# A change to a kernel

A Trainium2 kernel in raw Bass. Each change is traced through the code before it is run; then its result is given, and at the end why.

## The inputs

The reference program's inputs, by name, type and shape:

~~~text
x: float32 [16, 56, 128]
ctx_1024: float32 [16, 1500, 128]
L0_xattn_Wq: float32 [128, 128]
L0_xattn_bq: float32 [128]
L0_xattn_Wk: float32 [128, 128]
L0_xattn_bk: float32 [128]
L0_xattn_Wv: float32 [128, 128]
L0_xattn_bv: float32 [128]
L0_xattn_Wo: float32 [128, 128]
L0_ffn_w_gate: float32 [384, 128]
L0_ffn_w_up: float32 [384, 128]
L0_ffn_w_down: float32 [128, 384]
L1_xattn_Wq: float32 [128, 128]
L1_xattn_Wk: float32 [128, 128]
L1_xattn_Wv: float32 [128, 128]
L1_xattn_gru_wih: float32 [384, 128]
L1_xattn_gru_whh: float32 [384, 128]
L1_xattn_gru_bih: float32 [384]
L1_xattn_gru_bhh: float32 [384]
L1_xattn_slot_norm_w: float32 [128]
L1_xattn_input_norm_w: float32 [128]
L1_ffn_Wg: float32 [8, 128, 512]
L1_ffn_Wu: float32 [8, 128, 512]
L1_ffn_Wd: float32 [8, 512, 128]
~~~

## The kernel

This version passes the check below. Parts that the changes do not touch are left out, as marked.

~~~python
from contextlib import ExitStack
import numpy as np
import concourse.bass as bass
from concourse import mybir
F32 = mybir.dt.float32
F16 = mybir.dt.float16
I32 = mybir.dt.int32
ALU = mybir.AluOpType
ACT = mybir.ActivationFunctionType
AX = mybir.AxisListType
D = 128
BATCH = 16
TOK = 56
T = BATCH * TOK
HALF = T // 2
# ... lines 16 to 21 left out
HEADS, HD = 16, 8
GROUPS = 4
GH = HEADS // GROUPS
GR = GH * HD
# ... lines 26 to 37 left out
MAGIC = 1.5 * 2.0 ** 23
# ... lines 39 to 44 left out
FFN0 = 384
F0 = FFN0 // 128
WBLOCK = 32
# ... lines 48 to 58 left out
def wait(engine, semaphore, value):
    if isinstance(value, int) and value <= 0:
        return
    engine.wait_ge(semaphore, value)
# ... lines 63 to 70 left out
def build(nc, dram, out):
    with ExitStack() as ctx:
        def sbuf(name, shape, dt=F32, stack=ctx):
            return stack.enter_context(nc.sbuf_tensor(name, shape, dt))
        def sem(name):
            return ctx.enter_context(nc.semaphore(name))
        ps = ctx.enter_context(nc.psum_tensor("ps", [128, 8, 512], F32))
# ... lines 78 to 84 stand in the diff
        ctx_hi, ctx_lo = (t[:, 0:BATCH * CTX].rearrange("p (b c) -> p b c", b=BATCH) for t in (ctx_hi_flat, ctx_lo_flat))
        eps_ln = sbuf("eps_ln", [128, 1])
# ... lines 87 to 93 left out
        w0T = sbuf("w0T", [128, 9, 128])
        ident32 = sbuf("ident32", [128, 128])
        sa = ExitStack()
        w0_scale = sbuf("w0_scale", [128, 3 * FFN0 // WBLOCK], stack=sa)
        w0_inv = sbuf("w0_inv", [128, 3 * FFN0 // WBLOCK], stack=sa)
        woT = sbuf("woT", [128, 128], stack=sa)
        wk_hi = sbuf("wk_hi", [128, 128], F16, stack=sa)
# ... lines 101 to 107 stand in the diff
        slot_mask = sbuf("slot_mask", [3 * GR, GH], stack=sa)
        ident = sbuf("ident", [128, 128], F16, stack=sa)
        ctx32 = sbuf("ctx32", [128, CTX], stack=sa)
        rows_in = sbuf("rows_in", [128, NCH * D], stack=sa)
        k_hi = [sbuf(f"k_hi{p}", [128, CTX], F16, stack=sa) for p in range(2)]
# ... lines 113 to 116 left out
        q_rep = sbuf("q_rep", [3 * GR, GROUPS, T], F16, stack=sa)
        q_hi = sbuf("q_hi", [128, T], F16, stack=sa)
        v_aug = [sbuf(f"v_aug{p}", [128, NCH, GROUPS, VAUG], stack=sa) for p in range(2)]
        probs = [sbuf(f"probs{p}", [128, COLS], stack=sa) for p in range(RING_P)]
        out_raw = sbuf("out_raw", [128, GH, BATCH, TOK], stack=sa)
# ... lines 122 to 130 stand in the diff
        rows_sq = rows_in[0:CH].rearrange("p (c d) -> p c d", c=NCH)
        pick_sum = sbuf("pick_sum", [128, GH, 128], stack=sa)
        block_mask = sbuf("block_mask", [128, GH], stack=sa)
        neg_max = [ps[:, MAXB + p, 504:504 + MAXT] for p in range(2)]
        neg_pair = sbuf("neg_pair", [128, MAXT, 2], F16, stack=sa)
        sa.close()
        ROW = NCH * (D + 1)
        row_tiles = sbuf("row_tiles", [128, (RESIDENT + STREAMED) * ROW])
# ... lines 139 to 154 left out
        half_b = sbuf("half_b", [128, 2])
        to_query = sbuf("to_query", [128, 128])
# ... lines 157 to 165 stand in the diff
        q_unit = sbuf("q_unit", [128, 5], stack=sb)
        q_step_up = sbuf("q_step_up", [128, 5], stack=sb)
        sb.close()
        sc = ExitStack()
        query_hi = sbuf("query_hi", [128, T], F16, stack=sc)
# ... lines 171 to 207 left out
        first_params, k_params, params = sem("first_params"), sem("k_params"), sem("params")
# ... lines 209 to 211 left out
        magic_ready, constants = sem("magic_ready"), sem("constants")
        ready = sem("ready")
# ... lines 214 to 220 stand in the diff
        v_ready, v_done = sem("v_ready"), sem("v_done")
        max_ready, max_done = sem("max_ready"), sem("max_done")
# ... lines 223 to 231 left out
        late_moments, late_powers, late_norm = sem("late_moments"), sem("late_powers"), sem("late_norm")
        w0_step, w0_divided, w0_rounded, w0_turned, w0_done = sem("w0_step"), sem("w0_divided"), sem("w0_rounded"), sem("w0_turned"), sem("w0_done")
        later_params = sem("later_params")
# ... lines 235 to 241 stand in the diff
        f_ready, f_copied, sig_done, down_ready, x2_done = sem("f_ready"), sem("f_copied"), sem("sig_done"), sem("down_ready"), sem("x2_done")
        merged_ready, merged, weighted = sem("merged_ready"), sem("merged"), sem("weighted")
        c_scores, c_maxed, c_biased, c_exped, c_summed, c_inverted, c_weighted, c_attended = (
            sem("c_" + n) for n in ("scores", "maxed", "biased", "exped", "summed", "inverted", "weighted", "attended"))
        u_ready, u_den_done, u_inv_done, u_rows_done, u_turned, u_copied = (
            sem("u_" + n) for n in ("ready", "den_done", "inv_done", "rows_done", "turned", "copied"))
# ... lines 248 to 252 left out
        first_sd, first_inv, first_spread, first_slots, first_ready, first_hi, first_done = (
            sem("first_" + n) for n in ("sd", "inv", "spread", "slots", "ready", "hi", "done"))
# ... lines 255 to 297 left out
            return it * (BATCH - RESIDENT) + b - RESIDENT
        def rows_of(n):
# ... lines 300 to 305 stand in the diff
        FIRST_LATE = GATHERED * TOK
        WIDE = [HALF, AT_ONCE * TOK // 2, HALF, HALF]
        SPREAD = [(3, 4), (3, OUTB), (3, 4), (3, 4)]
        def late(k):
            return slice(FIRST_LATE + TOK * k, FIRST_LATE + TOK * (k + 1))
        NORMS = [(xT[:], probs[0][:], probs[1][:], normed)] + 3 * [(xT[:], centred_b, squared_b, stream[:])]
# ... lines 312 to 328 left out
        def blocks(t):
            return t[:].unsqueeze(2).to_broadcast([128, 3 * FFN0 // WBLOCK, WBLOCK])
        def by_batches(engine, first, last, body):
            with engine.Fori(0, (last - first) // 2) as turn:
                b = turn * 2 + first
                body(b, first % 2)
                body(b + 1, (first + 1) % 2)
# ... lines 336 to 343 stand in the diff
        LATER = 16 * len(later_list)
        @block.sync
        def _(sp):
            def load(b, p):
                wait(sp, ctx_split, b)
                sp.dma_start(ctx32[:], dram["ctxT"][b]).then_inc(ctx_loaded[p], 16)
            def load_rows(b):
                wait(sp, row_sq_done, b)
                sp.dma_start(rows_sq, dram["ctx_rows"][b]).then_inc(rows_in_loaded, 16)
            def stack(b, p):
                wait(sp, k_hi_done, NK * (b + 1))
                wait(sp, k_lo_done, NK * (b + 1))
                wait(sp, scores_ready, NCH * (b - 1))
                for g in range(GROUPS):
                    rows = slice(GR * g, GR * (g + 1))
                    for r, src in ((0, k_hi[p]), (1, k_lo), (2, k_hi[p])):
                        sp.dma_start(kstack[p][GR * r:GR * (r + 1), g, :], src[rows, :]).then_inc(stack_loaded[p], 16)
            for dst, name in first_list:
                sp.dma_start(dst, dram[name]).then_inc(first_params, 16)
            load(0, 0)
            for dst, name in k_list:
                sp.dma_start(dst, dram[name]).then_inc(k_params, 16)
            for dst, name in param_list:
                sp.dma_start(dst, dram[name]).then_inc(params, 16)
            load(1, 1)
            load_rows(0)
# ... lines 370 to 383 stand in the diff
            for g in range(GROUPS):
                for i in range(GH):
                    total, to = (GR * g + at for at in sum_rows(i))
# ... lines 387 to 392 stand in the diff
                sp.dma_start(ctx_rows_all[:, rows_of(n)], dram["ctx_rows_wide"][n % BATCH]).then_inc(rows_loaded[rows_of(n)], 16)
            for b in range(RESIDENT):
                slot_rows(b)
            sp.wait_ge(x2_done, 2)
            streamed = [n for n in range(UNITS_C) if n % BATCH >= RESIDENT]
            for i, n in enumerate(streamed):
                if i >= STREAMED:
                    sp.wait_ge(u_ready, streamed[i - STREAMED] // 2 + 1)
                slot_rows(n)
            sp.wait_ge(c_scores, UNITS_C)
            for e in range(EXPERTS):
                wait(sp, w1_lo_done, e - 1)
                for at, size, name in ((0, FFN1, "wg1"), (FFN1, FFN1, "wu1"), (2 * FFN1, F1 * D, "wd1")):
                    dst = w1_f32[e % 2][:, at:at + size]
                    if name == "wd1":
                        dst = dst.rearrange("p (f d) -> p f d", f=F1)
                    sp.dma_start(dst, dram[name][e]).then_inc(w1_loaded[e % 2], 16)
            sp.wait_ge(x4_done, 2)
            sp.dma_start(out, xT[:]).then_inc(stored, 16)
            sp.wait_ge(stored, 16)
        @block.gpsimd
        def _(pool):
            def split(b, p):
                if not (isinstance(b, int) and b < 2):
                    pool.wait_ge(ctx_loaded[p], landed(b, p, 1))
                    nc.gpsimd.tensor_copy(ctx_hi[:, b, :], ctx32[:]).then_inc(ctx_split_hi, 1)
                pool.wait_ge(ctx_split_hi, b + 1)
                nc.gpsimd.tensor_tensor(ctx_lo[:, b, :], ctx32[:], ctx_hi[:, b, :], ALU.subtract).then_inc(ctx_split, 1)
            def plain_queries(b, p):
                wait(pool, max_ready, UNITS * (b - 1))
                nc.gpsimd.tensor_tensor(
                    qdiag[p][:].rearrange("p (h t) -> p h t", h=HEADS),
                    q_hi[:, bass.ts(b, TOK)].unsqueeze(1).to_broadcast([128, HEADS, TOK]),
                    head_mask[:].unsqueeze(2).to_broadcast([128, HEADS, TOK]), ALU.mult).then_inc(qdiag_built, 1)
            def stacked_queries(b, p):
                wait(pool, scores_ready, NCH * (b - 1))
                rows = 3 * GR
                for g in range(GROUPS):
                    last = nc.gpsimd.tensor_tensor(
                        qstack[p][0:rows, GW * g:GW * (g + 1)].rearrange("p (s t) -> p s t", s=GH),
                        q_rep[:, g, bass.ts(b, TOK)].unsqueeze(1).to_broadcast([rows, GH, TOK]),
                        slot_mask[:].unsqueeze(2).to_broadcast([rows, GH, TOK]), ALU.mult)
                last.then_inc(q_built, 1)
            def row_squares(b):
                pool.wait_ge(rows_in_loaded, 16 * (b + 1))
                nc.gpsimd.tensor_tensor(rows_sq, rows_sq, rows_sq, ALU.mult).then_inc(rows_step, 1)
                for i in range(FOLDS):
                    half = D >> (i + 1)
                    pool.wait_ge(rows_step, FOLDS * b + i + 1)
                    a, z = rows_sq[:, :, 0:half], rows_sq[:, :, half:2 * half]
                    if i < FOLDS - 1:
                        nc.gpsimd.tensor_tensor(a, a, z, ALU.add).then_inc(rows_step, 1)
# ... lines 445 to 473 stand in the diff
                if k != ATTEND_SLOT:
                    return
# ... lines 476 to 480 left out
                nc.gpsimd.tensor_tensor(c_prob[n % PROBS], c_prob[n % PROBS],
                                        c_weight[n % 2][:].unsqueeze(2).to_broadcast([CH, NCH, TOK]), ALU.mult).then_inc(c_attended, 1)
            def inverse_root(g):
# ... lines 484 to 488 left out
                nc.gpsimd.tensor_scalar(rs_a[:], rs_a[:], -0.5, 1.5, ALU.mult, ALU.add).then_inc(r_step, 1)
# ... lines 490 to 511 left out
        def _(act):
# ... lines 513 to 516 left out
            def layernorm_sd(n, after_squares=None):
                _, centred, squared, _ = NORMS[n]
                wide = WIDE[n]
                for h in range(2):
                    act.wait_ge(ln_centred, 2 * n + h + 1)
                    nc.scalar.activation(squared[:, bass.ts(h, wide)], centred[:, bass.ts(h, wide)], ACT.Square).then_inc(ln_squared, 1)
                if after_squares:
                    after_squares()
                act.wait_ge(ln_var, n + 1)
                wait(act, ln_rstd, n)
                nc.scalar.activation(sd[:, 0:wide // 2], ps[:, 2, 0:wide // 2], ACT.Sqrt, bias=eps_ln[:]).then_inc(ln_sd, 1)
# ... lines 528 to 533 left out
            def k_high(b, p, j):
                act.wait_ge(k_ready, NK * b + j + 1)
                if not (isinstance(b, int) and b < 2):
                    wait(act, max_ready, UNITS * (b - 1))
                    wait(act, stack_loaded[p], landed(b - 2, p, STACK_DMAS))
                nc.scalar.activation(k_hi[p][:, bass.ts(j, KCOLS)], ps[:, MISC, 0:KCOLS], ACT.Identity,
                                     bias=bk_scaled[:]).then_inc(k_hi_done, 1)
            def v_evacuate(b, p, f):
                act.wait_ge(v_ready, NV * b + f + 1)
                wait(act, pv_done, WEIGHS * (b - 1))
                src = ps[0:CH, MISC, :].rearrange("p (n r) -> p n r", r=GR)
# ... lines 545 to 578 stand in the diff
                for c in range(NCH):
                    exp(b, c)
                    if c in KEYS_AT and KEYS_AT[c][0] <= batches:
                        later, j = KEYS_AT[c]
                        k_high(*others(b, p, later), j)
# ... lines 584 to 592 left out
            nc.scalar.activation(sd[:, 0:WIDE[1] // 2], ps[:, 2, 0:WIDE[1] // 2], ACT.Sqrt, bias=eps_ln[:]).then_inc(ln_sd, 1)
            act.wait_ge(late_moments, 2)
            nc.scalar.activation(late_sd, LATE(2), ACT.Sqrt, bias=eps_ln[:]).then_inc(late_powers, 1)
# ... lines 596 to 601 stand in the diff
            for i in range(2 * F0 * 2):
                act.wait_ge(f_ready, i + 1)
                dst = (up, gate)[i // (2 * F0)]
                nc.scalar.copy(dst[:, i % (2 * F0) // 2, bass.ts(i % 2, HALF)], ps[:, i % 6, 0:HALF]).then_inc(f_copied, 1)
            steps = [0]
            def magic_added(t, factor):
                nc.scalar.activation(t, t, ACT.Identity, bias=magic[:, 0:1], scale=factor).then_inc(act_step, 1)
                steps[0] += 1
                act.wait_ge(act_step, steps[0])
            def magic_removed(t, done):
                nc.scalar.activation(t, t, ACT.Identity, bias=magic[:, 1:2]).then_inc(done, 1)
# ... lines 613 to 618 left out
            nc.scalar.activation(sig[:, last, :], gate[:, last, :], ACT.Sigmoid, scale=q_scale[:, 2:3]).then_inc(sig_done, 1)
            for f in range(last):
                act.wait_ge(gate_rounded, f + 1)
                nc.scalar.activation(sig[:, f, :], gate[:, f, :], ACT.Sigmoid, scale=q_scale[:, 2:3]).then_inc(sig_done, 1)
            magic_added(up, q_inv[:, 1:2])
            magic_removed(up, up_rounded)
# ... lines 625 to 632 stand in the diff
                act.wait_ge(ln_centred, 4 + h + 1)
                nc.scalar.activation(squared[:, bass.ts(h, HALF)], centred[:, bass.ts(h, HALF)], ACT.Square).then_inc(ln_squared, 1)
            act.wait_ge(ln_var, 3)
            nc.scalar.activation(first_sd_rows, ps[:, 2, 0:GW], ACT.Sqrt, bias=eps_both[:], scale=1.0 + RMS_EPS).then_inc(first_sd, 1)
            act.wait_ge(ln_rstd, 2)
            nc.scalar.activation(sd[:], ps[:, 2, 0:GW], ACT.Sqrt, bias=eps_ln[:]).then_inc(ln_sd, 1)
            load_table(ACT.Exp)
            for h in range(2):
                act.wait_ge(first_ready, h + 1)
                nc.scalar.activation(query_hi[:, bass.ts(h, HALF)], ps[:, 6 + h, 0:HALF], ACT.Copy, scale=norm_w[:, 1:2]).then_inc(first_hi, 1)
            act.wait_ge(rms_inv_done, 2)
            act.wait_ge(merged, 1)
            def unit(n, k):
# ... lines 646 to 648 left out
                for c in range(NCH // SLOTS * k, NCH // SLOTS * (k + 1)):
                    last = nc.scalar.activation(c_prob[n % PROBS][:, c, :], ps[0:CH, 2 * (n % 2) + c // 6, bass.ts(c % 6, TOK)], ACT.Exp,
                                                bias=c_bias[n % 2][:, c:c + 1],
# ... lines 652 to 659 left out
            def gates(g):
                act.wait_ge(gates_ready, g + 1)
                wait(act, slots_done, g)
                for i in range(2):
                    last = nc.scalar.activation(tanh_rz[:, bass.ts(i, QT)], ps[:, TURN, bass.ts(i, QT)], ACT.Tanh,
                                                bias=half_b[:, i:i + 1], scale=0.5)
# ... lines 666 to 691 left out
        def _(dve):
            def layernorm(n, after_squares=None, after_roots=None):
                src, centred, _, dst = NORMS[n]
# ... lines 695 to 709 left out
            def k_low(b, p, j):
                dve.wait_ge(k_hi_done, NK * b + j + 1)
                if j == 0 and not (isinstance(b, int) and b == 0):
                    dve.wait_ge(stack_loaded[1 - p], landed(b - 1, 1 - p, STACK_DMAS))
                nc.vector.scalar_tensor_tensor(out=k_lo[:, bass.ts(j, KCOLS)], in0=ps[:, MISC, 0:KCOLS],
                                               scalar=bk_scaled[:], in1=k_hi[p][:, bass.ts(j, KCOLS)],
                                               op0=ALU.add, op1=ALU.subtract).then_inc(k_lo_done, 1)
# ... lines 717 to 741 left out
            nc.vector.memset(eps_rms[:], RMS_EPS).then_inc(ready, 1)
            nc.vector.memset(ctx_hi_flat[:, BATCH * CTX:], 0.0)
            nc.vector.memset(ctx_lo_flat[:, BATCH * CTX:], 0.0).then_inc(ready, 1)
            nc.vector.memset(magic[:, 0:1], MAGIC)
            nc.vector.memset(magic[:, 1:2], -MAGIC).then_inc(magic_ready, 1)
            nc.vector.memset(ps[:, OUTB, :], 0.0).then_inc(ready, 1)
            for p in range(2):
                nc.vector.memset(v_aug[p][:, :, :, HD:2 * HD], 1.0).then_inc(ready, 1)
            dve.wait_ge(first_params, 16 * len(first_list))
            def step(instruction, semaphore, value):
                instruction.then_inc(semaphore, 1)
                dve.wait_ge(semaphore, value)
            def split_weights():
# ... lines 755 to 757 left out
                nc.vector.tensor_scalar(bk_scaled[:], bias_qkv[:, 1:2], W_SCALE, None, ALU.mult)
                dve.wait_ge(wk_split, 2)
                nc.vector.scalar_tensor_tensor(out=wk_lo[:], in0=wkT, scalar=W_SCALE, in1=wk_hi[:], op0=ALU.mult, op1=ALU.subtract)
# ... lines 761 to 781 stand in the diff
                    shift_halves(0, 0)
            shift_rows(0, 0)
            k_low(1, 1, 0)
            maxima(1, 1, range(1))
            k_low(1, 1, 1)
# ... lines 787 to 816 left out
            def gathered_attention():
# ... lines 818 to 822 left out
                nc.vector.tensor_scalar(attended, attended, bias_qkv[:, 2:3], None, ALU.add).then_inc(attn_bias_done, 1)
            def late_attention(k):
# ... lines 825 to 827 left out
                nc.vector.reciprocal(late_sum[k], LATE(k)).then_inc(late_step, 1)
# ... lines 829 to 831 left out
                nc.vector.tensor_scalar(late_attended[k], late_attended[k], bias_qkv[:, 2:3], None, ALU.add).then_inc(late_ready, 1)
            def late_residual(k):
                dve.wait_ge(proj_ready, 3 + k)
                nc.vector.tensor_tensor(xT[:, late(k)], xT[:, late(k)], (ps[:, PROJ[0], 0:TOK], LATE(3))[k], ALU.add).then_inc(x1_done, 1)
            dve.wait_ge(ctx_split, BATCH)
            dve.wait_ge(out_done, GATHERED)
# ... lines 838 to 845 stand in the diff
                nc.vector.tensor_tensor(xT[:, at], xT[:, at], ps[:, PROJ[h], 0:FIRST_LATE // 2], ALU.add).then_inc(x1_done, 1)
            late_residual(0)
            for h in range(2):
                at = bass.ts(h, WIDE[1])
                dve.wait_ge(ln_mean, 3 + h)
                nc.vector.tensor_tensor(centred_b[:, at], xT[:, at], ps[:, PROJ[h], 0:WIDE[1]], ALU.subtract).then_inc(ln_centred, 1)
# ... lines 852 to 858 left out
            nc.vector.reciprocal(rstd[:, 0:WIDE[1] // 2], sd[:, 0:WIDE[1] // 2]).then_inc(ln_rstd, 1)
# ... lines 860 to 862 left out
            nc.vector.tensor_tensor(late_squared, late_centred, late_centred, ALU.mult).then_inc(late_powers, 1)
# ... lines 864 to 868 left out
            dve.wait_ge(late_powers, 2)
# ... lines 870 to 872 left out
            def row_norms():
                dve.wait_ge(rms_done, 1)
                nc.vector.reciprocal(rms_inv[:], row_sq[:]).then_inc(rms_inv_done, 1)
# ... lines 876 to 879 left out
            count = [0]
# ... lines 881 to 892 stand in the diff
                    chain(nc.vector.tensor_scalar(q_scale[:, k:k + 1], amax_all[:, k:k + 1], q_step_up[:, k:k + 1], 1e-12, ALU.mult, ALU.max))
                nc.vector.reciprocal(q_inv[:, k:k + 1], q_scale[:, k:k + 1]).then_inc(scale_done, 1)
                dve.wait_ge(scale_done, k + 1)
            def in_units_of(k, unit):
                nc.vector.tensor_scalar(q_unit[:, k:k + 1], q_inv[:, k:k + 1], unit, None, ALU.mult).then_inc(unit_done, 1)
                dve.wait_ge(unit_done, k - 2)
            def rounded(t, factor, done, value):
                chain(nc.vector.tensor_scalar(t, t, factor, MAGIC, ALU.mult, ALU.add))
# ... lines 901 to 914 stand in the diff
            dve.wait_ge(later_params, LATER)
            chain(nc.vector.tensor_tensor(half_b[:], gru_b[:, 0:2], gru_b[:, 3:5], ALU.add))
# ... lines 917 to 923 left out
            for i, f in enumerate((last, *range(last))):
                dve.wait_ge(sig_done, i + 1)
                if f == last:
                    dve.wait_ge(last_gate_rounded, 1)
# ... lines 928 to 934 stand in the diff
            chain(nc.vector.scalar_tensor_tensor(out=gate[:, 0:last, :], in0=gate[:, 0:last, :], scalar=MAGIC, in1=up[:, 0:last, :], op0=ALU.subtract, op1=ALU.mult))
            part_max(4, 0, gate[:, 0:last, :].rearrange("p f t -> p (f t)"))
            dve.wait_ge(gated_rounded, 1)
            chain(nc.vector.scalar_tensor_tensor(out=gate[:, last, :], in0=gate[:, last, :], scalar=MAGIC, in1=up[:, last, :], op0=ALU.subtract, op1=ALU.mult))
# ... lines 939 to 947 stand in the diff
                                               in1=xT[:, bass.ts(h, HALF)], op0=ALU.mult, op1=ALU.add).then_inc(x2_done, 1)
            dve.wait_ge(x2_done, 2)
            for h in range(2):
                at = bass.ts(h, HALF)
                dve.wait_ge(ln_mean, 4 + h + 1)
                nc.vector.tensor_tensor(centred_b[:, at], xT[:, at], ps[:, h, 0:HALF], ALU.subtract).then_inc(ln_centred, 1)
            dve.wait_ge(first_sd, 1)
            nc.vector.reciprocal(first_root, first_sd_rows).then_inc(first_inv, 1)
            dve.wait_ge(ln_sd, 3)
            nc.vector.reciprocal(rstd[:], sd[:]).then_inc(ln_rstd, 1)
            dve.wait_ge(ln_centred, 6)
            for h in range(2):
                at = bass.ts(h, HALF)
                dve.wait_ge(first_spread, h + 1)
                nc.vector.tensor_tensor(squared_b[:, at], centred_b[:, at], ps[:, FIRST_SPREAD + h, 0:HALF], ALU.mult).then_inc(first_slots, 1)
# ... lines 963 to 1083 left out
        def _(pe):
# ... lines 1085 to 1102 left out
            def keys(b, j):
                if j == 0:
                    wait(pe, ctx_split, b + 1)
                    wait(pe, v_done, NV * b)
                else:
                    pe.wait_ge(k_lo_done, NK * b + j)
                rhs_hi, rhs_lo = (t[:, b, bass.ts(j, KCOLS)] for t in (ctx_hi, ctx_lo))
                for i, (w, r) in enumerate(((wk_hi, rhs_hi), (wk_lo, rhs_hi), (wk_hi, rhs_lo))):
                    last = nc.tensor.matmul(ps[:, MISC, 0:KCOLS], w[:], r, start=(i == 0), stop=(i == 2))
                last.then_inc(k_ready, 1)
# ... lines 1113 to 1167 left out
            def first_keys():
                pe.wait_ge(constants, 1)
# ... lines 1170 to 1172 left out
            keys(0, 1)
            pe.wait_ge(ln_out, 2)
# ... lines 1175 to 1189 stand in the diff
                maxima(0, 0, first)
                if c in FIRST_VALUES:
                    values(0, FIRST_VALUES[c])
# ... lines 1193 to 1206 stand in the diff
            maxima(1, 1, range(1, UNITS_AHEAD))
            def main(b, p, batches=2, also=None):
# ... lines 1209 to 1274 left out
            pe.wait_ge(ln_rstd, 2)
            spread_wide(0)
# ... lines 1277 to 1296 stand in the diff
                wait(pe, f_copied, i - 5)
                m = 1 - i // (2 * F0)
                nc.tensor.matmul(ps[:, i % 6, 0:HALF], w0T[:, 3 * m + i % (2 * F0) // 2, :], stream[:, bass.ts(i % 2, HALF)],
# ... lines 1300 to 1309 stand in the diff
            pe.wait_ge(x2_done, 2)
            _, _, squared, _ = NORMS[2]
            for i in range(2):
                nc.tensor.matmul(ps[:, i, 0:HALF], ones_mean[:], xT[:, bass.ts(i, HALF)], start=True, stop=True).then_inc(ln_mean, 1)
# ... lines 1314 to 1324 left out
            for h in range(2):
                pe.wait_ge(first_slots, h + 1)
                nc.tensor.matmul(ps[:, 6 + h, 0:HALF], to_query[:], squared_b[:, bass.ts(h, HALF)], start=True, stop=True).then_inc(first_ready, 1)
# ... lines 1328 to 1418 left out
def layouts(inp):
# ... lines 1420 to 1422 left out
    c["xT"] = inp["x"].reshape(T, D).T
    c["ctxT"] = inp["ctx_1024"].transpose(0, 2, 1)
    c["ctx_rows"] = inp["ctx_1024"].reshape(BATCH, NCH, CH, D).transpose(0, 2, 1, 3)
# ... lines 1426 to 1439 stand in the diff
    for i in range(4):
        spread[32 * i, i, :] = 1.0
    c["spread"] = spread
    c["head_mask"] = (p[:, None] // HD == np.arange(HEADS)).astype(np.float32)
# ... lines 1444 to 1451 left out
    rows = [inp["L0_ffn_w_" + n].reshape(F0, 128, D).transpose(1, 0, 2).reshape(128, FFN0) for n in ("gate", "up")]
# ... lines 1453 to 1474 left out
~~~

## The check

Each version is built for the chip and then run in the instruction-level simulator with its race detector on. The run must end, and the outputs must be finite and agree with the reference within bounds. A version can fail by a data race, a semaphore race, a deadlock, NaN or inf, wrong values, a read of memory that it has not written, or a refusal by the build. The simulator fills memory that was never written with NaN and refuses most reads of bytes that still belong to an earlier tile. The race detector takes semaphore waits and drains, with what follows from them, as order. Queue order serves between TensorE's matmuls and transposes, except in the row-tile case below; on another engine it does not order a compute instruction's write after an earlier compute instruction's read, whatever the distance. It also counts as data races, when nothing orders them, two engines on one PSUM bank and 32-partition quadrant, reads included; two matmuls from different row tiles of one tiling mode into one bank and quadrant; and two Pool instructions in which different Q7 cores both read or both write the same 16 partitions, the cores being counted from each operand's start partition. A wait on an engine's compute instruction covers its earlier compute instructions. Most reads of SBUF or PSUM bytes last written under another tensor's name are refused, padding included.

## Change 1, to the kernel above

~~~diff
--- before.py
+++ after.py
@@ -78,7 +78,6 @@
         MAXB, OUTB, MISC = 4, 6, 7
         xT = sbuf("xT", [128, T])
         ones_mean = sbuf("ones_mean", [128, 128])
-        ones = sbuf("ones", [128, 128])
         spread = sbuf("spread", [128, 4, 128])
         ctx_hi_flat = sbuf("ctx_hi", [128, BATCH * CTX + PAD], F16)
         ctx_lo_flat = sbuf("ctx_lo", [128, BATCH * CTX + PAD], F16)
@@ -101,7 +100,6 @@
         wk_lo = sbuf("wk_lo", [128, 128], F16, stack=sa)
         wv_hi = sbuf("wv_hi", [128, 128], F16, stack=sa)
         wv_lo = sbuf("wv_lo", [128, 128], F16, stack=sa)
-        bq_rep = sbuf("bq_rep", [3 * GR, GROUPS], stack=sa)
         bias_qkv = sbuf("bias_qkv", [128, 3], stack=sa)
         bk_scaled = sbuf("bk_scaled", [128, 1], stack=sa)
         head_mask = sbuf("head_mask", [128, HEADS], stack=sa)
@@ -122,9 +120,9 @@
         tile_max = sbuf("tile_max", [128, MAXT, NK], stack=sa)
         early = out_raw[:].rearrange("p s b t -> p (s b t)")
         normed = early[:, 0:T]
-        w0 = early[:, T:T + 3 * FFN0].rearrange("p (m i) -> p m i", m=3)
-        w0_blocks = early[:, T:T + 3 * FFN0].rearrange("p (k i) -> p k i", i=WBLOCK)
-        wq_rep = early[:, 2048:2048 + 3 * 128].rearrange("p (g r) -> p g r", g=GROUPS)
+        q_lo = early[:, T:T + T // 2].bitcast(F16)
+        w0 = w0T[:].rearrange("p (m k) i -> p m (k i)", m=3)
+        w0_blocks = w0T[:].rearrange("p k (b i) -> p (k b) i", i=WBLOCK)
         wqT, wkT, wvT = (early[:, 2432 + 128 * i:2432 + 128 * (i + 1)] for i in range(3))
         attended, gathered_sum = (t[:, 0:GATHERED * TOK] for t in (ctx32, rows_in))
         late_sum, late_attended = ([rows_in[:, T + 64 * (2 * k + i):][:, 0:TOK] for k in range(2)] for i in range(2))
@@ -157,9 +155,7 @@
         to_gates = sbuf("to_gates", [128, 3 * D])
         sb = ExitStack()
         up, gate = (row_tiles[:, RESIDENT * ROW + F0 * T * i:][:, 0:F0 * T].rearrange("p (f t) -> p f t", f=F0) for i in range(2))
-        amax_part = sbuf("amax_part", [128, 5, 6], stack=sb)
-        amax_diag = sbuf("amax_diag", [128, 128], stack=sb)
-        amax = sbuf("amax", [128, 5], stack=sb)
+        amax_part = sbuf("amax_part", [128, 5, F0], stack=sb)
         amax_all = sbuf("amax_all", [128, 5], stack=sb)
         q_scale = sbuf("q_scale", [128, 5], stack=sb)
         q_inv = sbuf("q_inv", [128, 5], stack=sb)
@@ -214,7 +210,7 @@
         wk_split = sem("wk_split")
         ln_mean, ln_centred, ln_squared, ln_var, ln_sd, ln_rstd, ln_spread, ln_out = (
             sem("ln_" + n) for n in ("mean", "centred", "squared", "var", "sd", "rstd", "spread", "out"))
-        q_ready, q_hi_done, q_lo_done = sem("q_ready"), sem("q_hi_done"), sem("q_lo_done")
+        q_ready, q_hi_done, q_lo_done, q_rep_loaded = sem("q_ready"), sem("q_hi_done"), sem("q_lo_done"), sem("q_rep_loaded")
         q_built, qdiag_built = sem("q_built"), sem("qdiag_built")
         k_ready, k_hi_done, k_lo_done = sem("k_ready"), sem("k_hi_done"), sem("k_lo_done")
         stack_loaded = [sem(f"stack_loaded{p}") for p in range(2)]
@@ -235,7 +231,7 @@
         rows_loaded = [sem(f"rows_loaded{b}") for b in range(RESIDENT + STREAMED)]
         rows_in_loaded, rows_step, row_sq_done = sem("rows_in_loaded"), sem("rows_step"), sem("row_sq_done")
         rms_done, rms_inv_done, rms_col_done = sem("rms_done"), sem("rms_inv_done"), sem("rms_col_done")
-        q_step, amax_diag_done, amax_spread = sem("q_step"), sem("amax_diag_done"), sem("amax_spread")
+        q_step, amax_done, amax_spread = sem("q_step"), sem("amax_done"), sem("amax_spread")
         stream_rounded, gate_rounded, last_gate_rounded, up_rounded, gated_rounded, out_rounded = (
             sem(n + "_rounded") for n in ("stream", "gate", "last_gate", "up", "gated", "out"))
         scale_done, act_step, dve_out, unit_done = (sem(n) for n in ("scale_done", "act_step", "dve_out", "unit_done"))
@@ -300,6 +296,7 @@
             return n % BATCH if n % BATCH < RESIDENT else RESIDENT + streamed_load(n) % STREAMED
         def rows_landed(n):
             return 16 if n % BATCH < RESIDENT else 16 * (streamed_load(n) // STREAMED + 1)
+        AMAX_PARTS = (1, F0, F0, F0, 2)
         PROJ = (MAXB + 1, MISC)
         def LATE(i):
             return ps[:, MAXB, 64 * i:64 * i + TOK]
@@ -336,8 +333,8 @@
         block = ctx.enter_context(nc.Block())
         first_list = [(xT[:], "xT"), (ones_mean[:], "ones_mean"), (spread[:], "spread")]
         k_list = [(wkT, "wkT"), (wvT, "wvT"), (bias_qkv[:], "bias_qkv")]
-        param_list = [(wqT, "wqT"), (head_mask[:], "head_mask"), (wq_rep, "wq_rep"), (bq_rep[:], "bq_rep"),
-                      (slot_mask[:], "slot_mask"), (block_mask[:], "block_mask"), (ident32[:], "ident"), (w0, "w0"), (ones[:], "ones"), (woT[:], "woT")]
+        param_list = [(wqT, "wqT"), (head_mask[:], "head_mask"),
+                      (slot_mask[:], "slot_mask"), (block_mask[:], "block_mask"), (ident32[:], "ident"), (w0, "w0"), (woT[:], "woT")]
         param_list += [(t[3 * GR:STACK_ROWS].rearrange("p g c -> p (g c)"), "shift_rows") for t in kstack]
         PARAMS = 16 * len(param_list)
         later_list = [(slot_w, "slot_w"), (wv1, "wv1"), (wihT, "wihT"), (whhT[:], "whhT"), (norm_w[:], "norm_w"), (gru_b[:], "gru_b")]
@@ -370,14 +367,20 @@
             def turn(b, p):
                 load(b + 2, p)
                 stack(b, p)
-                if isinstance(b, int) and b == 0:
-                    load_rows(1)
-                load_rows(b + 2)
-            turn(0, 0)
-            turn(1, 1)
+                load_rows(b + 1)
+            sp.wait_ge(q_lo_done, 2)
+            for g in range(GROUPS):
+                sp.dma_start(q_rep[2 * GR:3 * GR, g, :], q_lo[GR * g:GR * (g + 1), :]).then_inc(q_rep_loaded, 16)
+            stack(0, 0)
+            load(2, 0)
+            load(3, 1)
+            stack(1, 1)
+            load_rows(1)
+            load_rows(2)
             sp.dma_start(pick_sum[:], dram["pick_sum"]).then_inc(picks_loaded, 16)
             by_batches(sp, 2, 14, turn)
             stack(14, 0)
+            load_rows(15)
             stack(15, 1)
             sp.wait_ge(row_sq_done, BATCH)
             sp.wait_ge(out_done, GATHERED)
@@ -387,6 +390,7 @@
                     sp.dma_start(gathered_sum[to:to + HD, :].rearrange("p (b t) -> p b t", b=GATHERED),
                                  out_raw[total:total + HD, i, 0:GATHERED, :]).then_inc(sums_gathered, 16)
             sp.wait_ge(x1_done, 4)
+            sp.wait_ge(w0_rounded, 1)
             for dst, name in later_list:
                 sp.dma_start(dst, dram[name]).then_inc(later_params, 16)
             def slot_rows(n):
@@ -445,29 +449,31 @@
                     else:
                         nc.gpsimd.tensor_tensor(row_sq[:, b, :].unsqueeze(2), a, z, ALU.add).then_inc(row_sq_done, 1)
             split(0, 0)
-            split(1, 1)
             pool.wait_ge(params, PARAMS)
             pool.wait_ge(q_hi_done, 2)
             plain_queries(0, 0)
-            pool.wait_ge(w0_step, 3)
-            nc.gpsimd.tensor_tensor(w0_blocks, w0_blocks, blocks(w0_inv), ALU.mult).then_inc(w0_divided, 1)
-            pool.wait_ge(q_hi_done, 2 + 2 * GROUPS)
-            pool.wait_ge(q_lo_done, 2 * GROUPS)
+            pool.wait_ge(q_rep_loaded, 16 * 3 * GROUPS)
             stacked_queries(0, 0)
-            pool.wait_ge(w0_step, 4)
-            nc.gpsimd.tensor_tensor(w0_blocks, w0_blocks, blocks(w0_scale), ALU.mult).then_inc(w0_rounded, 1)
+            split(1, 1)
             plain_queries(1, 1)
-            row_squares(0)
-            row_squares(1)
             def turn(b, p):
                 stacked_queries(b + 1, 1 - p)
                 split(b + 2, p)
                 plain_queries(b + 2, p)
-                row_squares(b + 2)
-            turn(0, 0)
+                row_squares(b + 1)
+            stacked_queries(1, 1)
+            split(2, 0)
+            plain_queries(2, 0)
+            row_squares(0)
+            row_squares(1)
             turn(1, 1)
             by_batches(pool, 2, 14, turn)
             stacked_queries(15, 1)
+            row_squares(15)
+            pool.wait_ge(w0_step, 3)
+            nc.gpsimd.tensor_tensor(w0_blocks, w0_blocks, blocks(w0_inv), ALU.mult).then_inc(w0_divided, 1)
+            pool.wait_ge(w0_step, 4)
+            nc.gpsimd.tensor_tensor(w0_blocks, w0_blocks, blocks(w0_scale), ALU.mult).then_inc(w0_rounded, 1)
             pool.wait_ge(rms_done, 1)
             pool.wait_ge(x1_done, 4)
             def unit(n, k):
@@ -545,34 +551,30 @@
                 dst = v_aug[p][0:CH, VCH * f:VCH * (f + 1)].rearrange("p c g r -> p (c g) r")
                 nc.scalar.activation(dst[:, :, 2 * HD:], src[:, :, 0:GR - HD], ACT.Copy, scale=1.0 / W_SCALE)
                 nc.scalar.activation(dst[:, :, 0:HD], src[:, :, GR - HD:], ACT.Copy, scale=1.0 / W_SCALE).then_inc(v_done, 1)
-            for b in range(2):
+            def context_high(b):
                 act.wait_ge(ctx_loaded[b], 16)
                 nc.scalar.copy(ctx_hi[:, b, :], ctx32[:]).then_inc(ctx_split_hi, 1)
-                if b == 0:
-                    act.wait_ge(ready, 3)
-                    layernorm_sd(0)
-                    act.wait_ge(constants, 1)
-                    k_high(0, 0, 0)
-                    k_high(0, 0, 1)
-            act.wait_ge(params, PARAMS)
+            context_high(0)
+            act.wait_ge(ready, 3)
+            layernorm_sd(0)
+            act.wait_ge(constants, 1)
+            k_high(0, 0, 0)
+            k_high(0, 0, 1)
             for i in range(2):
                 act.wait_ge(q_ready, i + 1)
                 nc.scalar.activation(q_hi[:, bass.ts(i, HALF)], ps[:, i, 0:HALF], ACT.Identity,
                                      bias=bias_qkv[:, 0:1]).then_inc(q_hi_done, 1)
-            for i in range(2 * GROUPS):
-                act.wait_ge(q_ready, i + 3)
-                g, h = i // 2, i % 2
-                nc.scalar.activation(q_rep[:, g, bass.ts(h, HALF)], ps[0:3 * GR, (2 + i) % 4, 0:HALF], ACT.Identity,
-                                     bias=bq_rep[:, g:g + 1]).then_inc(q_hi_done, 1)
             k_high(0, 0, 2)
+            act.wait_ge(q_hi_done, 2)
+            for r in range(2):
+                for g in range(GROUPS):
+                    nc.scalar.dma_start(q_rep[GR * r:GR * (r + 1), g, :], q_hi[GR * g:GR * (g + 1), :]).then_inc(q_rep_loaded, 16)
+            context_high(1)
             for c in range(NCH):
                 if c in FIRST_VALUES:
                     v_evacuate(0, 0, FIRST_VALUES[c])
                 if c == NCH - 1:
                     load_table(ACT.Exp)
-                if c == 8:
-                    act.wait_ge(w0_turned, 3)
-                    nc.scalar.copy(w0T[:].rearrange("p (k m) i -> p k (m i)", k=3), ps[:, 0:3, 0:3 * 128]).then_inc(w0_done, 1)
             k_high(1, 1, 0)
             k_high(1, 1, 1)
             def main(b, p, batches=2):
@@ -596,6 +598,8 @@
             act.wait_ge(row_sq_done, BATCH)
             nc.scalar.activation(row_sq[:], row_sq[:], ACT.Sqrt, bias=eps_rms[0:CH, :], scale=1.0 / D).then_inc(rms_done, 1)
             load_table(ACT.Sigmoid)
+            act.wait_ge(w0_turned, 1)
+            nc.scalar.copy(w0T[:].rearrange("p (k m) i -> p k (m i)", k=3), ps[:, 0:3, 0:3 * 128]).then_inc(w0_done, 1)
             act.wait_ge(merged_ready, 1)
             nc.scalar.activation(to_query[:], ps[:, 6, 0:128], ACT.Copy, scale=norm_w[:, 0:1])
             nc.scalar.activation(to_gates[:], ps[:, 6, 128:512], ACT.Copy, scale=norm_w[:, 1:2]).then_inc(weighted, 1)
@@ -625,8 +629,9 @@
             act.wait_ge(unit_done, 1)
             nc.scalar.activation(gate[:, last, :], gate[:, last, :], ACT.Identity, bias=magic[:, 0:1], scale=q_unit[:, 3:4]).then_inc(gated_rounded, 1)
             act.wait_ge(unit_done, 2)
-            magic_added(gate[:, last, :], q_unit[:, 4:5])
-            magic_removed(gate[:, last, :], out_rounded)
+            for h in range(2):
+                magic_added(gate[:, last, bass.ts(h, HALF)], q_unit[:, 4:5])
+                magic_removed(gate[:, last, bass.ts(h, HALF)], out_rounded)
             load_table(ACT.Sqrt)
             _, centred, squared, _ = NORMS[2]
             for h in range(2):
@@ -761,21 +766,13 @@
                 nc.vector.scalar_tensor_tensor(out=wv_lo[:], in0=wvT, scalar=W_SCALE, in1=wv_hi[:], op0=ALU.mult, op1=ALU.subtract).then_inc(constants, 1)
             layernorm(0, split_weights, lambda: k_low(0, 0, 0))
             k_low(0, 0, 1)
+            for i in range(2):
+                dve.wait_ge(q_hi_done, i + 1)
+                nc.vector.scalar_tensor_tensor(out=q_lo[:, bass.ts(i, HALF)], in0=ps[:, i, 0:HALF], scalar=bias_qkv[:, 0:1],
+                                               in1=q_hi[:, bass.ts(i, HALF)], op0=ALU.add, op1=ALU.subtract).then_inc(q_lo_done, 1)
+            k_low(0, 0, 2)
             dve.wait_ge(params, PARAMS)
             nc.vector.tensor_copy(ident[:], ident32[:]).then_inc(ready, 1)
-            step(nc.vector.tensor_reduce(w0_scale[:], w0_blocks, AX.X, ALU.max, apply_absolute_value=True), w0_step, 1)
-            step(nc.vector.tensor_scalar(w0_scale[:], w0_scale[:], 1.0 / 7.0, 1e-12, ALU.mult, ALU.max), w0_step, 2)
-            nc.vector.reciprocal(w0_inv[:], w0_scale[:]).then_inc(w0_step, 1)
-            for i in range(2 * GROUPS):
-                g, h = i // 2, i % 2
-                dve.wait_ge(q_hi_done, i + 3)
-                rows = slice(2 * GR, 3 * GR)
-                dst = q_rep[rows, g, bass.ts(h, HALF)]
-                nc.vector.scalar_tensor_tensor(out=dst, in0=ps[rows, (2 + i) % 4, 0:HALF], scalar=bq_rep[rows, g:g + 1],
-                                               in1=dst, op0=ALU.add, op1=ALU.subtract).then_inc(q_lo_done, 1)
-            k_low(0, 0, 2)
-            dve.wait_ge(w0_divided, 1)
-            nc.vector.tensor_scalar(w0, w0, MAGIC, MAGIC, ALU.add, ALU.subtract).then_inc(w0_step, 1)
             for c in range(NCH):
                 maxima(0, 0, step_units(FIRST_STEPS, c))
                 if c == NCH - 2:
@@ -838,8 +835,13 @@
             mixed(attended.rearrange("p (b t) -> p b t", b=GATHERED), slice(0, GATHERED))
             dve.wait_ge(pv_done, WEIGHS * (BATCH - 1))
             evacuate_output(BATCH - 2)
+            step(nc.vector.tensor_reduce(w0_scale[:], w0_blocks, AX.X, ALU.max, apply_absolute_value=True), w0_step, 1)
+            step(nc.vector.tensor_scalar(w0_scale[:], w0_scale[:], 1.0 / 7.0, 1e-12, ALU.mult, ALU.max), w0_step, 2)
+            nc.vector.reciprocal(w0_inv[:], w0_scale[:]).then_inc(w0_step, 1)
             gathered_attention()
             late_attention(0)
+            dve.wait_ge(w0_divided, 1)
+            nc.vector.tensor_scalar(w0, w0, MAGIC, MAGIC, ALU.add, ALU.subtract).then_inc(w0_step, 1)
             for h in range(2):
                 at = bass.ts(h, FIRST_LATE // 2)
                 dve.wait_ge(proj_ready, h + 1)
@@ -881,12 +883,9 @@
             def chain(instruction):
                 count[0] += 1
                 step(instruction, q_step, count[0])
-            def scale_of(k, parts):
-                if parts > 1:
-                    chain(nc.vector.reduce_max(amax[:, k:k + 1], amax_part[:, k, 0:parts], AX.X))
-                nc.vector.tensor_scalar(amax_diag[:], ident32[:], (amax if parts > 1 else amax_part[:, :, 0])[:, k:k + 1], None, ALU.mult).then_inc(amax_diag_done, 1)
+            def scale_of(k):
                 dve.wait_ge(amax_spread, k + 1)
-                chain(nc.vector.reduce_max(amax_all[:, k:k + 1], ps[:, 7, 0:128], AX.X))
+                chain(nc.vector.reduce_max(amax_all[:, k:k + 1], ps[:, 7, 0:128 * AMAX_PARTS[k]], AX.X))
                 if k < 3:
                     chain(nc.vector.tensor_scalar(q_scale[:, k:k + 1], amax_all[:, k:k + 1], 1.0 / QMAX, 1e-12, ALU.mult, ALU.max))
                 else:
@@ -901,14 +900,14 @@
                 nc.vector.tensor_scalar(t, t, MAGIC, None, ALU.subtract).then_inc(done, 1)
                 dve.wait_ge(done, value)
             def part_max(k, i, t):
-                chain(nc.vector.tensor_reduce(amax_part[:, k, i:i + 1], t, AX.X, ALU.max, apply_absolute_value=True))
+                nc.vector.tensor_reduce(amax_part[:, k, i:i + 1], t, AX.X, ALU.max, apply_absolute_value=True).then_inc(amax_done, 1)
             def copied_maxima(k, t):
-                for i in range(2 * F0):
-                    dve.wait_ge(f_copied, (k - 1) * 2 * F0 + i + 1)
-                    part_max(k, i, t[:, i // 2, bass.ts(i % 2, HALF)])
-                scale_of(k, 2 * F0)
+                for f in range(F0):
+                    dve.wait_ge(f_copied, 2 * ((k - 1) * F0 + f + 1))
+                    part_max(k, f, t[:, f, :])
+                scale_of(k)
             part_max(0, 0, stream[:])
-            scale_of(0, 1)
+            scale_of(0)
             chain(nc.vector.tensor_scalar(stream[:], stream[:], q_inv[:, 0:1], MAGIC, ALU.mult, ALU.add))
             nc.vector.tensor_scalar(stream[:], stream[:], MAGIC, q_scale[:, 0:1], ALU.subtract, ALU.mult).then_inc(stream_rounded, 1)
             row_norms()
@@ -928,7 +927,7 @@
                 chain(nc.vector.tensor_scalar(sig[:, f, :], sig[:, f, :], MAGIC_16, MAGIC_16 + TOP_16, ALU.add, ALU.min))
                 chain(nc.vector.scalar_tensor_tensor(out=gate[:, f, :], in0=sig[:, f, :], scalar=MAGIC_16, in1=gate[:, f, :], op0=ALU.subtract, op1=ALU.mult))
                 part_max(3, i, gate[:, f, :])
-            scale_of(3, F0)
+            scale_of(3)
             in_units_of(3, q_scale[:, 2:3])
             chain(nc.vector.tensor_scalar(gate[:, 0:last, :], gate[:, 0:last, :], q_unit[:, 3:4], MAGIC, ALU.mult, ALU.add))
             dve.wait_ge(up_rounded, 1)
@@ -939,9 +938,10 @@
             chain(nc.vector.tensor_scalar(q_step_up[:, 0:1], q_scale[:, 3:4], q_scale[:, 1:2], None, ALU.mult))
             chain(nc.vector.tensor_scalar(q_step_up[:, 4:5], q_step_up[:, 0:1], 1.0 / QMAX, None, ALU.mult))
             part_max(4, 1, gate[:, last, :])
-            scale_of(4, 2)
+            scale_of(4)
             in_units_of(4, q_step_up[:, 0:1])
-            rounded(gate[:, 0:last, :], q_unit[:, 4:5], dve_out, 1)
+            for h in range(2):
+                rounded(gate[:, 0:last, bass.ts(h, HALF)], q_unit[:, 4:5], dve_out, h + 1)
             for h in range(2):
                 dve.wait_ge(down_ready, h + 1)
                 nc.vector.scalar_tensor_tensor(out=xT[:, bass.ts(h, HALF)], in0=ps[:, h, 0:HALF], scalar=q_scale[:, 4:5],
@@ -1175,15 +1175,7 @@
             pe.wait_ge(params, PARAMS)
             for i in range(2):
                 nc.tensor.matmul(ps[:, i, 0:HALF], wqT, normed[:, bass.ts(i, HALF)], start=True, stop=True).then_inc(q_ready, 1)
-            for i in range(2 * GROUPS):
-                g, h = i // 2, i % 2
-                wait(pe, q_lo_done, i - 3)
-                if i == 2:
-                    pe.wait_ge(q_hi_done, 2)
-                nc.tensor.matmul(ps[0:3 * GR, (2 + i) % 4, 0:HALF], wq_rep[:, g, :], normed[:, bass.ts(h, HALF)],
-                                 start=True, stop=True).then_inc(q_ready, 1)
-                if i == 1:
-                    keys(0, 2)
+            keys(0, 2)
             pe.wait_ge(ready, 7)
             for c in range(NCH):
                 first, second = halves(step_units(FIRST_STEPS, c))
@@ -1193,14 +1185,6 @@
                 maxima(0, 0, second)
                 if c == NCH - 1:
                     shift(0, 0)
-                if c == 8:
-                    pe.wait_ge(q_lo_done, 2 * GROUPS)
-                    pe.wait_ge(w0_rounded, 1)
-                    for i in range(9):
-                        last = nc.tensor.transpose(ps[:, i // 3, bass.ts(i % 3, 128)], w0[:, i // 3, bass.ts(i % 3, 128)], ident32[:])
-                        if i % 3 == 2:
-                            last.then_inc(w0_turned, 1)
-            pe.wait_ge(w0_done, 1)
             keys(1, 0)
             maxima(1, 1, range(1))
             keys(1, 1)
@@ -1277,20 +1261,29 @@
             pe.wait_ge(late_powers, 1)
             nc.tensor.matmul(LATE(2), ones_mean[:], late_squared, start=True, stop=True).then_inc(late_moments, 1)
             spread_wide(1)
+            pe.wait_ge(w0_rounded, 1)
+            pe.wait_ge(late_powers, 2)
+            for i in range(3 * F0):
+                last = nc.tensor.transpose(ps[:, i // 3, bass.ts(i % 3, 128)], w0T[:, i, :], ident32[:])
+            last.then_inc(w0_turned, 1)
             pe.wait_ge(ln_out, 4)
             def keep_busy(n):
                 for _ in range(n):
                     nc.tensor.matmul(ps[:, 5, 0:512], ctx_hi[:, 0, 0:128], ctx_hi[:, 0, 0:512], start=True, stop=True)
             def spread_maxima(k):
-                pe.wait_ge(amax_diag_done, k + 1)
-                nc.tensor.matmul(ps[:, 7, 0:128], ones[:], amax_diag[:], start=True, stop=True).then_inc(amax_spread, 1)
-            keep_busy(5)
+                for i in range(AMAX_PARTS[k]):
+                    pe.wait_ge(amax_done, sum(AMAX_PARTS[:k]) + i + 1)
+                    last = nc.tensor.matmul(ps[:, 7, bass.ts(i, 128)], amax_part[:, k, i:i + 1].to_broadcast([128, 128]), ident32[:],
+                                            start=True, stop=True)
+                last.then_inc(amax_spread, 1)
+            keep_busy(2)
             spread_maxima(0)
             pe.wait_ge(later_params, LATER)
             nc.tensor.matmul(ps[:, 6, 0:128], slot_w[:, 0, :], slot_w[:, 1, :], start=True, stop=True)
             nc.tensor.matmul(ps[:, 6, 128:512], wv1, wihT, start=True, stop=True).then_inc(merged_ready, 1)
             keep_busy(2)
             pe.wait_ge(stream_rounded, 1)
+            pe.wait_ge(w0_done, 1)
             for i in range(4 * F0):
                 if i == 9:
                     spread_maxima(1)
@@ -1300,10 +1293,10 @@
                                  start=True, stop=True).then_inc(f_ready, 1)
             for k in range(2, 5):
                 spread_maxima(k)
-            keep_busy(9)
-            pe.wait_ge(dve_out, 1)
-            pe.wait_ge(out_rounded, 1)
+            keep_busy(5)
             for h in range(2):
+                pe.wait_ge(dve_out, h + 1)
+                pe.wait_ge(out_rounded, h + 1)
                 for f in range(F0):
                     last = nc.tensor.matmul(ps[:, h, 0:HALF], w0T[:, 6 + f, :], gate[:, f, bass.ts(h, HALF)], start=(f == 0), stop=(f == F0 - 1))
                 last.then_inc(down_ready, 1)
@@ -1426,14 +1419,11 @@
     c["ctx_rows_wide"] = np.pad(c["ctx_rows"], ((0, 0), (0, 128 - CH), (0, 0), (0, 1)))
     wq = inp["L0_xattn_Wq"][f].T
     c["wqT"] = wq
-    c["wq_rep"] = np.stack([np.concatenate([wq[:, GR * g:GR * (g + 1)]] * 3, 1) for g in range(GROUPS)], 1)
     c["wkT"] = inp["L0_xattn_Wk"][f].T
     c["wvT"] = inp["L0_xattn_Wv"][f].T
     c["woT"] = inp["L0_xattn_Wo"].T[value_order()]
     c["bias_qkv"] = np.stack([inp["L0_xattn_b" + n][order] for n, order in (("q", f), ("k", f), ("v", value_order()))], 1)
-    c["bq_rep"] = np.concatenate([inp["L0_xattn_bq"][f].reshape(GROUPS, GR).T] * 3, 0)
     c["ones_mean"] = np.full((128, 128), 1.0 / D, np.float32)
-    c["ones"] = np.ones((128, 128), np.float32)
     c["shift_rows"] = np.full((2, GROUPS * CTX), SHIFT_SCALE, np.float16)
     c["ident"] = np.eye(128, dtype=np.float32)
     spread = np.zeros((128, 4, 128), np.float32)
~~~

### Trace

**Step 1. Hunks in order.**
- `ones` and `bq_rep` go.
- `q_lo` is fp16 over `out_raw` floats 896..1343. `w0` and `w0_blocks` become views of `w0T`. `wq_rep` goes.
- `amax_part` shrinks to [128,5,3]. `amax_diag` and `amax` go.
- `q_rep_loaded` and `amax_done` are new; `AMAX_PARTS = (1,3,3,3,2)`.
- `param_list` is shorter.
- SP: q_lo DMAs come first, stacks, loads and row loads are reordered, and a `w0_rounded` wait is added.
- Pool: `split(1,1)`, `row_squares` and both w0 multiplies move.
- ACT: q_hi DMAs are added, the w0T copy moves late, and the output rounding is split in halves.
- DVE: `q_lo` is computed, w0 quantisation moves late, and `part_max` no longer chains.
- PE: the replica q matmuls go, transposes move late into banks 0..2, maxima spread by broadcast into bank 7, and the down waits are per half.
- Host: unused inputs go.

**Step 2. Shapes of the aliases.** `w0T` is [128,9,128]. With m=3 it gives [128,3,384]; with i=32 it gives 9*4 = 36 blocks, matching 3*384/32 = 36 for `w0_scale`. `out_raw` has 4*16*56 = 3584 floats. `normed` holds 0..895, `q_lo` 896..1343, and the weights 2432..2815. Nothing overlaps.

**Step 3. Are the q_rep values the same?** Rows 0..31 and 32..63 come from `q_hi[GR*g:GR*(g+1)]`, rows 64..95 from `q_lo`. Removed `wq_rep` held columns `GR*g..` of the same `wq`, three times, with the same bias order, so output row r of group g equals row 32g+r of the plain query. Low part: `(ps + bias) - q_hi`, as before. The order hi, hi, lo matches kstack's k_hi, k_lo, k_hi. The values agree.

**Step 4. Ordering of q_hi, q_lo and q_rep.** ACT waits `q_hi_done` 2 before its 8 DMAs; SP waits `q_lo_done` 2 before its 4. All 12 add 16, total 192, and Pool waits `16 * 3 * GROUPS` = 192, the full sum, so sharing one semaphore between two queues is harmless. Could the DVE read of banks 0 and 1 meet another engine? DVE waits `q_hi_done` i+1, so ACT has left bank i. A batch 0 score needs qstack, built after 192, hence after `q_lo_done` 2. PE's `keys(0, 2)` writes MISC (bank 7). Later `out_raw` writes follow pv, which follows those scores, so `q_lo` has been read by then.

**Step 5. Removed `act.wait_ge(params, PARAMS)`.** The q evacuation reads `bias_qkv`, from `k_list`. ACT has waited `constants` 1, incremented after DVE's `bk_scaled` instruction, which reads it. `q_ready` also follows PE's own params wait. Covered.

**Step 6. Startup cycle?** PE issues q matmuls, then `keys(0,2)`, which needs `k_lo_done` 2. DVE completes `k_low(0,0,1)` before it waits on q_hi. ACT does q_hi, then `k_high(0,0,2)`; DVE does q_lo, `k_low(0,0,2)`, then ident, which PE wants through `ready` 7 only after keys(0,2). SP: `load(1,1)` needs `ctx_split` 1, given by split(0,0). The q_lo DMAs follow, then stack(0,0) with counts 3 and 3. Pool gets 192, then stacked(0), then split(1,1), needing `ctx_split_hi` 2 from `context_high(1)`, which sits after ACT's DMAs. SP's load(2,0) needs ctx_split 2; load(3,1) needs 3 from Pool's split(2,0), which needs load(2,0). No circle.

**Step 7. Row loads.** load_rows(b) waits `row_sq_done` b.
- First: load_rows(0) early; load_rows(1) needs row_squares(0), which follows plain_queries(2,0) with `max_ready` UNITS. Batch 0 maxima use k_hi and qdiag, and stack(0,0) and stack(1,1) are already issued.
- load_rows(2) needs row_squares(1). Pool's turn(1,1) squares 2.
- Middle, b=6: SP loads rows 7, needing 7 squares, of which Pool's turn 5 gives the seventh.
- Last: SP turn 13 loads 14, then 15 between stack(14) and stack(15). Pool turn 13 squares 14, the tail 15.

Does load_rows(15) hold up stack(15) for ever? Pool turn 13 needs scores of 13 batches and maxima of 14, neither needing stack(15). All 16 are counted.

**Step 8. w0 late.** DVE had waited params, so `w0T` is loaded. w0_step runs 1,2,3; Pool divides after 3 and gives `w0_divided`; DVE rounds to 4; Pool multiplies and gives `w0_rounded`. Pool reaches this after row_squares(15), and SP's gather wait on row_sq_done 16 precedes those multiplies, so late_attention(0) cannot circle back. `w0_scale` and `w0_inv` lie in `sa`, under `row_tiles`. SP writes rows and later parameters only after `sp.wait_ge(w0_rounded, 1)`. The places of `centred_b` and `squared_b` are left out, so their overlap with these 288 bytes cannot be settled.

**Step 9. Transposes into banks 0..2.** The last printed foreign use is ACT's Sqrt from bank 2. PE waited `ln_rstd` 2, which comes after DVE's use of that Sqrt result. `late_powers` 2 further covers ACT's LATE(2) read. PE matmuls complete in program order per the Trainium skill's TensorE page, so `w0_turned` on the last covers all nine. ACT's copy over `w0T` waits on it, so the transposes have read their source. `w0_done` gates the FFN matmuls. ACT waits w0_turned before merged_ready, and PE does them in that order.

**Step 10. Maxima.** With lhsT a broadcast column and ident32 moving, out[m,n] = amax[n]; the reduction over n gives the global maximum in each partition. Three parts fill 384 of 512 columns. Each matmul starts anew on disjoint columns, and clearing bits does not harm data, as the skill's PSUM page says. amax_done thresholds: 1; 2,3,4; 5,6,7; 8,9,10; 11,12. At i==9, spread 1 needs amax_done 4, hence f_copied 6; nine matmuls are already issued. Does PE overwrite bank 7 while DVE reduces? The next threshold is raised by a part_max that DVE issues after the chained reduction. The printed f_copied waits are 2*((k-1)*3+f+1), ending at 12.

**Step 11. part_max without chain.** Could a later write hit the tile still being read? After part_max(3,i) the next gate write is at another f; whole-tile writes follow `scale_of(3)`, whose amax_spread depends on every part. part_max(4,0) reads 0:last, and the next write is to `last`. ACT's final rounding waits `unit_done` 2, after scale_of(4). Ordered.

**Step 12. Halved rounding.** ACT adds and waits act_step for each half; out_rounded goes 1, 2. DVE gives dve_out 1, 2. PE waits both at h+1. Banks 0 and 1 were last copied at f_copied 8; spread 2 implied 12. Keep_busy writes bank 5, free for the same reason.

**Step 13. New operands.** Step 0 on a stationary operand is a plain access pattern. The DVE fp16 output is in SBUF. Space shrinks. Left-out uses of `ones` cannot be excluded, though its printed use is replaced.

**Step 14. Weighing.** No printed line gives a fault. The riskiest new access is the late Pool read of `w0_scale` and `w0_inv` under storage reused by `row_tiles`; `sp.wait_ge(w0_rounded, 1)` closes it for the DMAs. The residual risk is a hidden alias or a hidden helper relying on a removed PE wait. The forecast is a pass.

Verdict before the run: it passes the check (chance of passing: 82 in 100).

### Result

The version passed the check. It also gave the right result on a Trainium2 chip.

## Why change 1 passed

A near version failed with a data race:

~~~text
RaceCondition: Single-core race (core 0)
WRITE(row_tiles) without proper synchronization with prior op READ(w0_scale) which is Pool instruction #245, but this WRITE is only synchronized with Pool instructions through #244. The current op is SDMA packets on HWDGE queue of SP (qSPDynamicHW) engines 0,1,2,3,4,5,6,7,8,9,10,11,12,13,14,15 (#266 on engine 0).
Prior Instruction I-667 :  PL TensorTensor wait:S[w0_step]>=4 out=[dt.float32@w0T_set:[[1152, 128], [1, 1152]]] in=[dt.float32@w0T_set:[[1152, 128], [1, 1152]], dt.float32@w0_scale_set:[[36, 128], [1, 36], [0, 32]]] op=AluOpType.mult  update:S[w0_rounded]++1
[cut]
~~~

From that version to this one:

~~~diff
--- before.py
+++ after.py
@@ -391,4 +391,5 @@
                                  out_raw[total:total + HD, i, 0:GATHERED, :]).then_inc(sums_gathered, 16)
             sp.wait_ge(x1_done, 4)
+            sp.wait_ge(w0_rounded, 1)
             for dst, name in later_list:
                 sp.dma_start(dst, dram[name]).then_inc(later_params, 16)
~~~

The easiest place to break is the w0 quantisation, which now runs at the end of the attention phase. Its last Pool multiply reads `w0_scale`, and that tensor belongs to stack `sa`. After `sa.close()` the same bytes can belong to `row_tiles`, which SP fills by DMA. `sp.wait_ge(w0_rounded, 1)` stands before SP's `later_list` DMAs and the `slot_rows` DMAs, so both start after that multiply has completed.

The near version lacked only this line. Its message names a WRITE of `row_tiles` from SP's queue against the READ of `w0_scale` by Pool instruction #245, whose update is `w0_rounded`. The write was ordered only through #244. That fits the code: `x1_done` 4 comes from DVE after `dve.wait_ge(w0_divided, 1)`, which covers the first Pool multiply. The second waits for `w0_step` 4 and gives only `w0_rounded`. The message does not say which SP DMA wrote.

The deciding rule is in the message and in the check as stated: reused bytes need a semaphore path from the last reader to a writer issued by another engine. In the kernel before the change, both multiplies ran early in Pool's stream, PE waited for `w0_rounded` at `c == 8`, and much waited-on work lay between them and SP's `x1_done` wait.

The trace in hindsight. The forecast was right. Step 8 decided it: it placed `w0_scale` and `w0_inv` under `row_tiles`, counted 288 bytes (2 × 36 × 4), and closed the DMA writes with the `w0_rounded` wait. The near version's message confirms the overlap for `w0_scale`. Step 8's doubt about `centred_b` and `squared_b`, step 13's about left-out uses of `ones`, and step 14's about hidden aliases or helpers rested on left-out lines; the pass shows no fault from them in the simulator. Step 7's statement of what batch 0 maxima read rests on a left-out body.

To carry over. When work on a scratch tensor moves later in a kernel whose stack allocation is reused, find the last reader of that scratch and check that each DMA into the reused bytes comes behind a wait that covers that instruction; a wait that covers only an earlier instruction of the same chain is not enough.
